# A change to a kernel

A Trainium2 kernel in raw Bass. Each change is traced through the code before it is run; then its result is given, and at the end why.

## The inputs

The reference program's inputs, by name, type and shape:

~~~text
x: float32 [4, 256, 128]
ctx_1024: float32 [4, 1601, 128]
fside_BxSxS2_0: float32 [4, 256, 1601]
mask_Bx1x1xS2_ff0: float32 [4, 1, 1, 1601]
L0_attn_Wqkv: float32 [384, 128]
L0_attn_Wo: float32 [128, 128]
L0_xattn_Wq: float32 [4, 128, 16, 64]
L0_xattn_Wk: float32 [4, 128, 16, 64]
L0_xattn_Wv: float32 [4, 128, 16, 64]
L0_xattn_Wo: float32 [4, 16, 64, 128]
L0_xattn_Wth: float32 [4, 1, 32]
L0_xattn_bth: float32 [4, 32]
L0_xattn_Wto: float32 [4, 32, 1]
L0_xattn_bto: float32 [4, 1]
L0_xattn_Wf1: float32 [4, 128, 512]
L0_xattn_bf1: float32 [4, 512]
L0_xattn_Wf2: float32 [4, 512, 128]
L0_xattn_bf2: float32 [4, 128]
L0_ffn_Wg: float32 [8, 128]
L0_ffn_W1: float32 [8, 256, 128]
L0_ffn_W2: float32 [8, 128, 256]
L0_ffn_W3: float32 [8, 256, 128]
~~~

## The kernel

This version passes the check below. Parts that the changes do not touch are left out, as marked.

~~~python
from contextlib import ExitStack
import concourse.bass as bass
from concourse import mybir
F32 = mybir.dt.float32
F32R = mybir.dt.float32r
ALU = mybir.AluOpType
ACT = mybir.ActivationFunctionType
P = 128
B, S, D, T = 4, 256, 128, 1601
FT = S // P
L, HEADS, HD, HID = 4, 16, 64, 32
STEPS = L * B
PAIRS = HEADS // 2
UNITS = HEADS * FT
TT = -(-T // P)
LAST = T - (TT - 1) * P
TE = T + T % 2
TG = 4
CUT = 1024
FILT, FB = 512, 4
SH, SHD, GH = 16, 8, 4
SG = SH // GH
E, EH, CAP = 8, 256, 128
TOK = B * S
# ... lines 25 to 36 stand in the diff
AT_FINAL = PER_PAIR * (PAIRS - 1 - AHEAD)
AT_FIRST = AT_FINAL + len(flat(FINAL))
AT_SECOND = AT_FIRST + PER_PAIR
TASKS = AT_SECOND + len(flat(SECOND))
# ... lines 41 to 43 left out
NORMS = 2
CHAIN_SA = 3 + 4
CHAIN_STEP = 2 * 4 + 1
def task_number(s, local):
    return OPENED + s * TASKS + local
def opening(emit):
    first = len(START)
# ... lines 51 to 53 left out
def turn_of(s, emit, each_j):
# ... lines 55 to 57 left out
    with each_j(0, (PAIRS - 1 - AHEAD) // 2) as j:
        for half in range(2):
            one(s, 2 * j + AHEAD + half, half, MIDDLE, 2 * PER_PAIR * j + PER_PAIR * half, PER_PAIR * half,
                2 * PER_PAIR * j + PER_PAIR * (half - 1) + qk)
    one(s, PAIRS - 2, 0, MIDDLE, AT_FINAL - PER_PAIR, AT_FINAL - PER_PAIR, AT_FINAL - 2 * PER_PAIR + qk)
    one(s, PAIRS - 1, 1, FINAL, AT_FINAL, AT_FINAL, AT_FINAL - PER_PAIR + qk)
    one(s + 1, 0, 0, MIDDLE, AT_FIRST, AT_FIRST, AT_FINAL + flat(FINAL).index("QK"))
    one(s + 1, 1, 1, SECOND, AT_SECOND, AT_SECOND, AT_FIRST + qk)
# ... lines 66 to 72 stand in the diff
    step, pair = (s, p) if p < PAIRS else (s + 1, p - PAIRS)
    return (step // B * PAIRS + pair) % (L * PAIRS)
def build(nc, d):
    with ExitStack() as ctx:
        def sb(name, shape):
            return ctx.enter_context(nc.sbuf_tensor(name, shape, F32))
        def sem(name):
            return ctx.enter_context(nc.semaphore(name))
        psum = ctx.enter_context(nc.psum_tensor("banks", [P, 8, 512], F32))
        ident = sb("ident", [P, P])
        half = sb("half", [P, 8])
# ... lines 84 to 86 left out
        xs = sb("xs", [P, B, FT, D])
        x_sa = sb("x_sa", [P, B, FT, D])
        dist = sb("dist", [P, 2, FT, T])
        maskb = sb("maskb", [P, T])
        relu = sb("relu", [P, 2, FT, T])
        nb_next = sb("nb_next", [P, FT, T])
        nb_cur = sb("nb_cur", [P, FT, T])
        ctxT = sb("ctxT", [P, 2, 2, TE])
# ... lines 95 to 103 stand in the diff
        bf2 = sb("bf2", [P, D])
        xcur = sb("xcur", [P, FT, D])
        xmid = sb("xmid", [P, FT, D])
        xn = sb("xn", [P, FT, D])
        xnT = sb("xnT", [P, 2, S])
        q_sb = sb("q_sb", [P, 2, S])
# ... lines 110 to 119 stand in the diff
        vv = sb("vv", [P, TILES])
        sd = sb("sd", [P, TILES])
        rs = sb("rs", [P, TILES])
        def sems(*names):
            return [sem(n) for n in names]
# ... lines 125 to 140 stand in the diff
            "sa_pTc", "sa_pv", "sa_on", "sa_oT", "sa_oTc", "sa_y")
        sa_added = sem("sa_added")
        (mo_x, mo_xT, mo_xTc, mo_sc, mo_scc, mo_max, mo_e, mo_w, mo_wT, mo_h, mo_sil, mo_g, mo_y,
         mo_acc, out_ready) = sems(
# ... lines 145 to 148 left out
        sin = flatD1[:, 4 * D:8 * D].rearrange("p (a b) -> p a b", a=FT)
        wqkvT = flatD1[:, 8 * D:11 * D]
        woT = flatD1[:, 11 * D:12 * D]
        cmask = flatD1[:, 12 * D:15 * D]
# ... lines 153 to 159 stand in the diff
        qkT = flatT[:, 1536:2048].rearrange("p (a b) -> p a b", a=2)
        o_sa = flatT[:, 2048:2304].rearrange("p (a b) -> p a b", a=2)
        oT_sa = flatT[:, 2304:2560]
        v_sa = flatT[:, 2560:3072].rearrange("p (i a b) -> p i a b", i=2, a=FT)
# ... lines 164 to 181 left out
        flatP = prob[:, :, :].rearrange("p a b -> p (a b)")
        rooms = ((flatR, 2, 6), (flatP, 0, 3), (flatT, 0, 3), (flatV, 0, 3), (flatC, 0, 3))
        gat = [room[:, i * TOK:(i + 1) * TOK] for room, lo, hi in rooms for i in range(lo, hi)]
        sc8 = flatN[0:E, 0:TOK]
# ... lines 186 to 192 stand in the diff
        wT = sb("wT", [P, TILES, E])
        x_tiles = d["x"].rearrange("b (t p) d -> p b t d", p=P)
        f_tiles = d["fside"].rearrange("b (t p) k -> b p t k", p=P)
        def tiles_of(g):
            return range(4 * g, min(4 * g + 4, TT))
        def rows_of(t):
            return P if t < TT - 1 else LAST
        block = ctx.enter_context(nc.Block())
        def apart(eng):
            eng.sem_inc(carried, 1)
# ... lines 203 to 211 stand in the diff
            for dst, name in ((ident[:], "ident"), (wqkvT, "wqkvT"), (woT, "woT"), (hmask[:], "hmask"),
                              (cmask, "cmask"), (cos, "cos"), (sin, "sin")):
                sp.dma_start(dst, d[name]).then_inc(const_ld, 16)
            for dst, name in ((coef[:, 0], "wth"), (coef[:, 1], "bth"), (negc[:], "wto"), (nbto[:], "bto")):
                sp.dma_start(dst, d[name].to_broadcast(dst.shape)).then_inc(coef_ld, 16)
            sp.dma_start(xs[:], x_tiles).then_inc(x_ld, 16)
            sp.dma_start(maskb[:], d["mask"][0].to_broadcast([P, T])).then_inc(mask_ld, 16)
            sp.dma_start(dist[:, 0], f_tiles[0]).then_inc(dist_ld, 16)
            sp.wait_ge(nmask_done, 1)
            sp.dma_start(maskb[:], d["mask"][1].to_broadcast([P, T])).then_inc(mask_ld, 16)
            for b in range(B):
                if b >= 1:
                    sp.wait_ge(sa_qkv, FT * b)
                sp.dma_start(sa_xT, d["xT"][b]).then_inc(xT_ld, 16)
            sp.wait_ge(x_written, B)
            sp.wait_ge(dist_ld, 16)
# ... lines 228 to 270 stand in the diff
                        sp.dma_start(dist[:, s % 2], f_tiles[(s + 2) % B]).then_inc(dist_ld, 16)
                    elif at == AT_FIRST:
# ... lines 273 to 278 stand in the diff
            sp.wait_ge(mo_x, 1)
            sp.dma_start(wgT, d["wgT"]).then_inc(gate_ld, 16)
            for e in range(2):
                sp.dma_start(w13[:, e], d["wexp"][e, :, 0:2 * EH]).then_inc(exp_ld[e], 16)
            sp.dma_start(w2, d["wexp"][:, :, 2 * EH:3 * EH].rearrange("e p c -> p e c")).then_inc(w2_ld, 16)
            for e in range(2, E):
                sp.wait_ge(mo_h, 4 * (e - 1))
                sp.dma_start(w13[:, e % 2], d["wexp"][e, :, 0:2 * EH]).then_inc(exp_ld[e % 2], 16)
            sp.wait_ge(out_ready, 1)
# ... lines 288 to 297 stand in the diff
            nc.gpsimd.memset(ctxT[:, :, :, T:TE], 0.0)
            nc.gpsimd.memset(half[:], 0.5).then_inc(half_set, 1)
            pool.wait_ge(half_set, 1)
# ... lines 301 to 304 left out
            def split_ctxT(s, parity):
                high, low = ctxT[:, parity, 0, 0:T], ctxT[:, parity, 1, 0:T]
                pool.wait_ge(ctxT_ld, 16 * (s + 1))
                nc.gpsimd.tensor_copy(high.bitcast(F32R), ctxT_in[:]).then_inc(ctxT_high, 1)
                pool.wait_ge(ctxT_high, s + 1)
                nc.gpsimd.tensor_tensor(low.bitcast(F32R), ctxT_in[:], high, ALU.subtract).then_inc(ctxT_split, 1)
# ... lines 311 to 314 left out
            with pool.Fori(0, STEPS) as s:
                pool.wait_ge(scores, 2 * UNITS * s + 2)
# ... lines 317 to 322 left out
        def _(pe):
            mat = nc.tensor.matmul
            def turn(out, in_, k=P):
                return nc.tensor.transpose(out, in_, ident[0:k, 0:k])
            pe.wait_ge(const_ld, 16 * 7)
            def sa_project(b):
                pe.wait_ge(xT_ld, 16 * (b + 1))
                if b is not FIRST_BATCH:
                    pe.wait_ge(sa_scored, 2 * GH * SG * b)
# ... lines 332 to 340 left out
            def sa_head_scores(b, g):
                for h in range(GH):
                    pe.wait_ge(sa_qm, GH * (b * SG + g) + h + 1)
# ... lines 344 to 346 left out
            def sa_outputs(b, g):
                group = b * SG + g
                for h in range(GH):
                    pe.wait_ge(sa_exp, GH * group + h + 1)
                    if h >= 2:
                        pe.wait_ge(sa_pTc, GH * group + h - 1)
# ... lines 353 to 355 left out
                pe.wait_ge(sa_pTc, GH * group + GH)
# ... lines 357 to 367 left out
            def sa_batch(b, more):
# ... lines 369 to 377 left out
                pe.wait_ge(sa_on, (b + 1) * SG)
# ... lines 379 to 386 left out
            sa_project(FIRST_BATCH)
            sa_turn(FIRST_BATCH)
            sa_head_scores(FIRST_BATCH, 0)
# ... lines 390 to 398 stand in the diff
                    for ft in range(FT):
                        last = turn(ps[:, ft * P:(ft + 1) * P], xn[:, ft, :])
                elif kind in ("Q", "Q0"):
                    pe.wait_ge(w_ld[parity], 16 * (s * (PAIRS // 2) + p // 2 + 1))
                    last = mat(ps[:, 0:S], wpair[:, parity, 0, :], xnT[:, 0], start=True, stop=True)
# ... lines 404 to 421 stand in the diff
                    for i in range(2):
                        f = 2 * int(kind[1]) + i
                        last = mat(ps[:, i * S:(i + 1) * S], wf1[:, f * P:(f + 1) * P], xnT[:, 1],
                                   start=True, stop=True)
                else:
                    ft = int(kind[1]) - 2
                    for f in range(FB):
                        last = mat(ps[:, 0:P], hT[:, f, ft * P:(ft + 1) * P], wf2[:, f, :],
                                   start=(f == 0), stop=(f == FB - 1))
                last.then_inc(mm, 1)
            def unit_scores(s, u, k, parity, qk_task, of_step):
                n = s * UNITS + u
                if qk_task is not None:
                    pe.wait_ge(mm_copied, qk_task + 3)
                for c, (lo, hi) in enumerate(((0, CUT), (CUT, TE))):
                    pe.wait_ge(scored, 2 * n + c + 1)
                    for i, a in enumerate(range(lo, hi, 512)):
# ... lines 439 to 495 stand in the diff
            pe.wait_ge(mo_xTc, 1)
            pe.wait_ge(gate_ld, 16)
            for c in range(2):
                last = mat(psum[0:E, 2 + c, :], wgT, x2T[:, c * 512:(c + 1) * 512], start=True, stop=True)
# ... lines 500 to 512 left out
            pe.wait_ge(mo_g, 4 * E)
# ... lines 514 to 530 left out
        def _(act):
            fun = nc.scalar.activation
            def bias_relu(n, buf, slot):
                act.wait_ge(term_done, n + 1)
                fun(relu[:, buf], slot, ACT.Relu, bias=coef[:, 1, bass.ds(n, 1)],
                    scale=coef[:, 0, bass.ds(n, 1)]).then_inc(relu_done, 1)
            act.wait_ge(coef_ld, 16 * 4)
            act.wait_ge(dist_ld, 16)
            def sa_exps(b, g):
                for h in range(GH):
                    for a in range(2):
                        act.wait_ge(sa_scored, 2 * GH * (b * SG + g) + 2 * h + a + 1)
                        part = s_sa[:, g % 2, h, 0:P] if a == 0 else s_sa[:, g % 2, h, P:3 * P]
                        last = fun(part, part, ACT.Exp, scale=-1.0, bias=nm_sa[:, g % 2, a, h:h + 1],
                                   accum_out=rs_sa[:, g % 2, a, h:h + 1])
                    last.then_inc(sa_exp, 1)
            def sa_batch(b, more):
                for g in range(SG):
# ... lines 549 to 551 left out
                    for h in range(GH):
                        act.wait_ge(sa_pT, GH * group + h + 1)
                        fun(pT_sa[:, h, :], psum[:, 4 + h % 2, 0:3 * P], ACT.Copy).then_inc(sa_pTc, 1)
# ... lines 555 to 562 left out
                bias_relu(i, i, dist[:, 0])
            sa_exps(FIRST_BATCH, 0)
# ... lines 565 to 586 stand in the diff
                for k in range(4):
                    u = 4 * p + k
# ... lines 589 to 598 stand in the diff
            act.wait_ge(mo_max, 1)
            fun(ex8, sc8, ACT.Exp, bias=sm8[:, 0:1]).then_inc(mo_e, 1)
            for i in range(4 * E):
# ... lines 602 to 604 left out
                fun(sil[:, i % 2, :], psum[:, HBANKS[i % 4], :], ACT.Silu).then_inc(mo_sil, 1)
        @block.vector
        def _(dve):
            v = nc.vector
            chain = {"base": 0, "n": 0}
            def link(ins):
                chain["n"] += 1
                ins.then_inc(dve_chain, 1)
                dve.wait_ge(dve_chain, chain["base"] + chain["n"])
            def norm_stats(src, width, before):
# ... lines 615 to 621 left out
                v.tensor_scalar(vv[:, 0:width], mv[:, 0:width, 1], before, None, ALU.add).then_inc(var_ready, 1)
# ... lines 623 to 632 left out
            def bias_term(n, buf, first, tiles=range(FT), out=nb_next):
                if 0 in tiles:
                    dve.wait_ge(relu_done, n + 1)
                    dve.wait_ge(term_done, n + 2)
# ... lines 637 to 641 left out
                if FT - 1 in tiles:
                    last.then_inc(term_done, 1)
# ... lines 644 to 647 left out
            dve.wait_ge(mask_ld, 16)
# ... lines 649 to 653 left out
            def sa_rotate(b):
                dve.wait_ge(sa_qkv, FT * (b + 1))
                for ft in range(FT):
                    ps = psum[:, ft, 0:2 * D]
# ... lines 658 to 663 left out
                v.tensor_tensor(qkr, rot1, rot2, ALU.add).then_inc(sa_rope, 1)
            def sa_mask_queries(g):
                for h in range(GH):
                    v.tensor_scalar(qm[:, g % 2, h, :], qkT[:, 0, :], hmask[:, g * GH + h:g * GH + h + 1], None,
                                    ALU.mult).then_inc(sa_qm, 1)
            def sa_mask_scores(b, g):
                for h in range(GH):
                    dve.wait_ge(sa_scores, GH * (b * SG + g) + h + 1)
# ... lines 672 to 683 left out
            def sa_batch(b, more):
                chain["base"], chain["n"] = after_front + b * CHAIN_SA, 0
                for g in range(SG):
# ... lines 687 to 697 left out
                    v.reciprocal(ri_sa[:], rs_sa[:, g % 2]).then_inc(sa_ri, 1)
                    dve.wait_ge(sa_ri, group + 1)
                    lo, hi = g * GH * SHD, (g + 1) * GH * SHD
                    v.tensor_tensor(o_sa[:, :, lo:hi].rearrange("p a (h c) -> p a h c", c=SHD),
                                    psum[:, 7, 0:2 * GH * SHD].rearrange("p (a h c) -> p a h c", a=2, c=SHD),
                                    ri_sa[:].rearrange("p a (h o) -> p a h o", o=1).to_broadcast([P, 2, GH, SHD]),
                                    ALU.mult).then_inc(sa_on, 1)
# ... lines 705 to 707 left out
                v.tensor_copy(oT_sa, psum[:, 6, 0:S]).then_inc(sa_oTc, 1)
# ... lines 709 to 712 left out
                v.memset(tick[:], 0.0).then_inc(sa_added, 1)
# ... lines 714 to 723 left out
            def copy(kind, s, n, bank, p, parity):
                ps = psum[:, bank, :]
                dve.wait_ge(mm, n + 1)
                if kind[0] == "X":
                    last = v.tensor_copy(xnT[:, int(kind == "XN2")], ps[:, 0:S])
                elif kind in ("Q", "Q0"):
                    for h in range(2):
                        k = slice(h * HD, (h + 1) * HD)
                        last = v.tensor_scalar(q_sb[k, h, :], ps[k, 0:S], -float(HD) ** -0.5, None, ALU.mult)
                elif kind in ("QK", "QK0"):
                    high, low = (qk_sb[:, parity, i].rearrange("p h c -> p (h c)") for i in range(2))
# ... lines 735 to 747 stand in the diff
                elif kind[0] == "H":
                    for i in range(2):
                        f = 2 * int(kind[1]) + i
                        last = v.tensor_scalar(hT[:, f, :], ps[:, i * S:(i + 1) * S], bf1[:, f:f + 1], 0.0,
                                               ALU.add, ALU.max)
# ... lines 753 to 782 stand in the diff
                v.tensor_scalar(maskb[:], maskb[:], -1.0, nbto[:, bass.ds(s, 1)], ALU.mult, ALU.add
                                ).then_inc(nmask_done, 1)
                dve.wait_ge(nmask_done, s + 1)
            def pair(s, p, parity, kind, base, odd, qk_task):
                off = 0
                leads = isinstance(p, int) and p == 0
                if leads:
# ... lines 790 to 796 stand in the diff
                    if normed == 1:
                        dve.wait_ge(x_written, s + 2)
                        source = xs[:, (s + 1) % B]
                    elif normed == 2:
                        dve.wait_ge(mm_copied, base + 2)
# ... lines 802 to 808 left out
                    if normed == 2:
                        dve.wait_ge(ffn_ld, 16 * 4 * s)
                        link(v.tensor_tensor(xmid[:], xcur[:],
# ... lines 812 to 823 stand in the diff
            v.tensor_copy(x_sa[:], xs[:]).then_inc(x_kept, 1)
            norm(B, lambda t: xs[:, 0, t, :], FT, 0.0, 1e-6, lambda t: xn[:, t, :], xn_done)
            dve.wait_ge(term_done, HID + 2)
            v.tensor_copy(nb_cur[:], nb_next[:]).then_inc(nb_copied, 1)
# ... lines 828 to 838 left out
            first = B + 1 + NORMS * STEPS
            dve.wait_ge(x_written, B + STEPS)
            dve.wait_ge(dist_ld, 16 * (STEPS + 2))
            dve.wait_ge(relu_done, HID * (STEPS + 1) + 4 * AHEAD)
            dve.wait_ge(x_kept, 1)
            dve.wait_ge(exped, STEPS * UNITS + 4 * AHEAD)
# ... lines 845 to 852 left out
            v.tensor_copy(x2T, psum[:, 0:2, :].rearrange("p a b -> p (a b)")).then_inc(mo_xTc, 1)
# ... lines 854 to 856 left out
            def gate(i):
                dve.wait_ge(mo_sil, i + 1)
                v.tensor_tensor(gat[i // 2][:, i % 2 * 512:(i % 2 + 1) * 512], sil[:, i % 2, :],
                                psum[:, HBANKS[i % 4] + 1, :], ALU.mult).then_inc(mo_g, 1)
            assert 2 * (CAP // 8) == 4 * E
            for r in range(CAP // 8):
                link(v.max(top8[:], work))
                if r == 0:
                    v.tensor_scalar(sm8[:, 0:1], top8[:, 0:1], -1.0, None, ALU.mult).then_inc(mo_max, 1)
                    v.memset(tick[:], 0.0).then_inc(mo_scc, 1)
                gate(2 * r)
                link(v.match_replace(out=work, in_to_replace=top8[:], in_values=work, imm_value=-BIG))
# ... lines 869 to 874 stand in the diff
            v.tensor_scalar(w8, w8, sm8[:, 2:3], None, ALU.mult).then_inc(mo_w, 1)
            dve.wait_ge(mo_wT, 1)
            link(v.tensor_copy(wT[:], psum[:, 6, 0:TILES * E].rearrange("p (t e) -> p t e", e=E)))
            for e in range(E):
# ... lines 879 to 888 left out
            dve.wait_ge(mo_acc, 2 * E)
            norm(first + 2, lambda t: acc[:, t, :], TILES, 1e-5, 0.0, lambda t: yout[:, t, :], out_ready)
def kernel(**inputs):
# ... lines 892 to 894 left out
    def f(name):
        return np.ascontiguousarray(inputs[name])
    x, ctx = f("x"), f("ctx_1024")
# ... lines 898 to 907 stand in the diff
    pos = np.arange(S, dtype=np.float32)
    freq = np.exp(-np.float32(np.log(10000.0)) * np.arange(0, SHD, 2, dtype=np.float32) / np.float32(SHD))
    angle = np.repeat(pos[:, None] * freq[None, :].astype(np.float32), 2, axis=1)
    sign = np.tile(np.array([-1.0, 1.0], np.float32), SHD // 2)
    wide = lambda a: np.tile(a.astype(np.float32), (1, 2 * SH)).reshape(FT, P, 2 * D).transpose(1, 0, 2)
    upper = np.where(np.arange(P)[None, :] > np.arange(P)[:, None], 1e30, 0.0).astype(np.float32)
    cmask = np.concatenate([upper, np.zeros((P, P), np.float32), upper], axis=1)
# ... lines 915 to 923 stand in the diff
        "bto": f("L0_xattn_bto").reshape(L)[steps].reshape(1, -1),
        "wf1": f("L0_xattn_Wf1"), "wf2": f("L0_xattn_Wf2").reshape(L, FB, P, D).transpose(0, 2, 1, 3),
        "bf1": f("L0_xattn_bf1").reshape(L, FB, P).transpose(0, 2, 1), "bf2": f("L0_xattn_bf2").reshape(L, 1, D),
        "wgT": f("L0_ffn_Wg").T,
# ... lines 928 to 937 left out
~~~

## The check

Each version is built for the chip and then run in the instruction-level simulator with its race detector on. The run must end, and the outputs must be finite and agree with the reference within bounds. A version can fail by a data race, a semaphore race, a deadlock, NaN or inf, wrong values, a read of memory that it has not written, or a refusal by the build. The simulator fills memory that was never written with NaN and refuses most reads of bytes that still belong to an earlier tile. The race detector takes semaphore waits and drains, with what follows from them, as order. Queue order serves between TensorE's matmuls and transposes, except in the row-tile case below; on another engine it does not order a compute instruction's write after an earlier compute instruction's read, whatever the distance. It also counts as data races, when nothing orders them, two engines on one PSUM bank and 32-partition quadrant, reads included; two matmuls from different row tiles of one tiling mode into one bank and quadrant; and two Pool instructions in which different Q7 cores both read or both write the same 16 partitions, the cores being counted from each operand's start partition. A wait on an engine's compute instruction covers its earlier compute instructions. Most reads of SBUF or PSUM bytes last written under another tensor's name are refused, padding included.

## Change 1, to the kernel above

~~~diff
--- before.py
+++ after.py
@@ -25,12 +25,18 @@
 TILES = TOK // P
 BIG = 3.0e38
 START = ["XN1", "Q0", "QK0"]
-OPENING = [(None, "VO", "Q"), (None, "QK0"), ("PV",), ("PV",)]
-MIDDLE = [("PV", "VO", "Q"), ("PV", "QK"), ("PV", "OT"), ("PV", "Y")]
-FINAL = [("PV", "VO"), ("PV", "XN1"), ("PV", "Q", "OT"), ("PV", "QK", "Y")]
-SECOND = [("PV", "VO", "Q", "XN2"), ("PV", "QK", "H0"), ("PV", "OT", "H1"), ("PV", "Y", "Y2", "Y3")]
+OPENING = [("Q",), ("QK0",), (), ("PVa",)]
+MIDDLE = [("Q",), ("PVb", "QK"), ("OA", "OB"), ("PVa",)]
+FINAL = [(), ("PVb", "XN1"), ("OA", "OB", "Q"), ("QK", "PVa")]
+SECOND = [("Q", "XN2"), ("PVb", "QK", "H0"), ("OA", "OB", "H1"), ("PVa", "Y2", "Y3")]
 def flat(kind):
-    return [name for slot in kind for name in slot if name]
+    return [name for slot in kind for name in slot]
+GROUPS = 20
+SLOT_AT = (0, 6, 10, 16)
+TURN_AT = ((0, 1, 4, 5), (0, 1, 2, 3), (0, 1, 2, 3), (0, 1, 2, 3))
+VALUE_AT = {0: {2: 2, 3: 3}, 2: {0: 4, 1: 5}}
+def group_number(s, p, k, j):
+    return (s * PAIRS + p) * GROUPS + (SLOT_AT[k] + j - 2)
 AHEAD = 2
 PER_PAIR = len(flat(MIDDLE))
 OPENED = len(START) + len(flat(OPENING)) + PER_PAIR
@@ -66,7 +72,7 @@
 def pair_of(name, p, parity):
     if name in ("Q", "QK", "QK0"):
         return p + 1, 1 - parity
-    if name in ("OT", "Y"):
+    if name in ("OA", "OB", "PVb"):
         return p - 1, 1 - parity
     return p, parity
 def weights_row(s, p):
@@ -95,9 +101,9 @@
         ctxT_in = sb("ctxT_in", [P, T])
         prob = sb("prob", [P, 2, T])
         probT = sb("probT", [P, 2, TT, P])
-        ctxN = sb("ctxN", [P, 2, TT, P])
-        wpair = sb("wpair", [P, 2, 5, P])
-        vo = sb("vo", [P, 2, 2, P])
+        value = sb("value", [P, 2, TT, P])
+        wpair = sb("wpair", [P, 2, 3, P])
+        wo = sb("wo", [P, 2, P])
         wf1 = sb("wf1", [P, FILT])
         wf2 = sb("wf2", [P, FB, D])
         bf1 = sb("bf1", [P, FB])
@@ -110,10 +116,9 @@
         qk_sb = sb("qk_sb", [P, 2, 2, 2, S])
         nmA = sb("nmA", [P, 4])
         nm = sb("nm", [P, 4])
-        rsum = sb("rsum", [P, 4])
+        rsum = sb("rsum", [P, 2, 4])
         rinv = sb("rinv", [P, 4])
-        On = sb("On", [P, 2, 4, P])
-        OT = sb("OT", [P, 4, P])
+        outT = sb("outT", [P, FT, P])
         hT = sb("hT", [P, FB, S])
         bn = sb("bn", [P, TILES, 6])
         mv = sb("mv", [P, TILES, 2])
@@ -125,16 +130,17 @@
         (const_ld, coef_ld, x_ld, xT_ld, out_st) = sems("const_ld", "coef_ld", "x_ld", "xT_ld", "out_st")
         (dist_ld, gate_ld, sa_ri, mo_n, carried) = sems("dist_ld", "gate_ld", "sa_ri", "mo_n", "carried")
         w_ld = sems("w_ld0", "w_ld1")
-        (mask_ld, ctxT_ld, ctxN_ld, ffn_ld) = sems("mask_ld", "ctxT_ld", "ctxN_ld", "ffn_ld")
+        wo_ld = sems("wo_ld0", "wo_ld1")
+        (mask_ld, ctxT_ld, ffn_ld) = sems("mask_ld", "ctxT_ld", "ffn_ld")
         (ctxT_high, ctxT_split, qk_high, x_kept) = sems("ctxT_high", "ctxT_split", "qk_high", "x_kept")
         exp_ld = sems("expert_ld0", "expert_ld1")
         w2_ld = sem("w2_ld")
         (half_set, nmask_done, nb_copied, dve_chain, var_ready, std_ready, x_written,
          xn_done) = sems("half_set", "nmask_done", "nb_copied", "dve_chain", "var_ready",
                          "std_ready", "x_written", "xn_done")
-        (scores, scored, exped, turned, turn_copied, on_done, rinv_done, mm, mm_copied,
+        (scores, scored, exped, turned, turn_copied, rinv_done, mm, mm_copied,
          relu_done, term_done) = sems("scores", "scored", "exped", "turned", "turn_copied",
-                                      "on_done", "rinv_done", "mm", "mm_copied", "relu_done", "term_done")
+                                      "rinv_done", "mm", "mm_copied", "relu_done", "term_done")
         (sa_qkv, sa_rope, sa_turned, sa_qm, sa_scores, sa_scored, sa_exp, sa_pT, sa_pTc,
          sa_pv, sa_on, sa_oT, sa_oTc, sa_y) = sems(
             "sa_qkv", "sa_rope", "sa_turned", "sa_qm", "sa_scores", "sa_scored", "sa_exp", "sa_pT",
@@ -153,7 +159,7 @@
         sa_xT = flatD1[:, 15 * D:17 * D]
         hmask = sb("hmask", [P, SH])
         flatT = probT[:, :, :, :].rearrange("p a b c -> p (a b c)")
-        flatV = ctxN[:, :, :, :].rearrange("p i a b -> p (i a b)")
+        flatV = value[:, :, :, :].rearrange("p i a b -> p (i a b)")
         qkr = flatT[:, 0:512].rearrange("p (a b) -> p a b", a=2)
         rot1 = flatT[:, 512:1024].rearrange("p (a b) -> p a b", a=2)
         rot2 = flatT[:, 1024:1536].rearrange("p (a b) -> p a b", a=2)
@@ -186,7 +192,7 @@
         work = flatN[0:E, TOK:2 * TOK]
         ex8 = flatN[0:E, 2 * TOK:3 * TOK]
         keep = hT[0:E, :, :].rearrange("p a b -> p (a b)")
-        w8 = On[0:E, :, :, :].rearrange("p a b c -> p (a b c)")
+        w8 = ctxT_in[0:E, 0:TOK]
         top8 = sb("top8", [E, 8])
         sm8 = sb("sm8", [E, 4])
         tick = sb("tick", [P, 1])
@@ -203,9 +209,7 @@
         @block.sync
         def _(sp):
             sp.sem_inc(scored, 2)
-            sp.sem_inc(turned, 2 * TG)
             sp.sem_inc(turn_copied, 2)
-            sp.sem_inc(on_done, 4)
             sp.sem_inc(mm_copied, 2)
             sp.sem_inc(term_done, 2)
             sp.sem_inc(sa_added, 1)
@@ -228,43 +232,38 @@
             sp.dma_start(dist[:, 1], f_tiles[1]).then_inc(dist_ld, 16)
             for p in range(2):
                 sp.dma_start(wpair[:, p], d["wpair"][p]).then_inc(w_ld[p], 16)
+                sp.dma_start(wo[:, p], d["wo"][p]).then_inc(wo_ld[p], 16)
             def load_ctxT(s):
                 sp.dma_start(ctxT_in[:], d["ctxT"][s % B]).then_inc(ctxT_ld, 16)
-            def load_ctxN(s, parity):
-                rows = d["ctx"][s % B]
-                whole = (TT - 1) * P
-                sp.dma_start(ctxN[:, parity, 0:TT - 1], rows[0:whole].rearrange("(t p) d -> p t d", p=P)
-                             ).then_inc(ctxN_ld, 16)
-                sp.dma_start(ctxN[0:LAST, parity, TT - 1], rows[whole:T]).then_inc(ctxN_ld, 16)
             def load_ffn(s):
                 layer = s // B % L
                 for dst, name in ((wf1, "wf1"), (wf2, "wf2"), (bf1, "bf1")):
                     sp.dma_start(dst[:], d[name][layer]).then_inc(ffn_ld, 16)
                 sp.dma_start(bf2[:], d["bf2"][layer].to_broadcast([P, D])).then_inc(ffn_ld, 16)
-            def load_weights(s, p, number, half):
+            def load_weights(s, p, half):
+                sp.wait_ge(turned, 4 if isinstance(s, int) and s == 0 and p == 0 else group_number(s, p, 0, 3) + 1)
+                apart(sp)
+                sp.dma_start(wpair[:, half], d["wpair"][weights_row(s, p + 2)]).then_inc(w_ld[half], 16)
+            def load_wo(s, p, number, half):
                 sp.wait_ge(mm, number + 1)
                 apart(sp)
-                sp.dma_start(wpair[:, half], d["wpair"][weights_row(s, p)]).then_inc(w_ld[half], 16)
+                sp.dma_start(wo[:, 1 - half], d["wo"][weights_row(s, p + 1)]).then_inc(wo_ld[1 - half], 16)
             load_ctxT(0)
-            load_ctxN(0, 0)
             load_ffn(0)
             sp.wait_ge(term_done, HID + 3)
             sp.dma_start(maskb[:], d["mask"][2 % B].to_broadcast([P, T])).then_inc(mask_ld, 16)
-            load_weights(0, 2, len(START) + flat(OPENING).index("VO"), 0)
-            load_weights(0, 3, OPENED - PER_PAIR + flat(MIDDLE).index("VO"), 1)
+            load_weights(0, 0, 0)
+            load_weights(0, 1, 1)
+            load_wo(0, 1, OPENED - PER_PAIR + flat(MIDDLE).index("OB"), 1)
             with sp.Fori(0, STEPS) as s:
                 starts = [PER_PAIR * i for i in range(PAIRS - AHEAD)] + [AT_FIRST, AT_SECOND]
                 for i, at in enumerate(starts):
                     name = FINAL if at == AT_FINAL else SECOND if at == AT_SECOND else MIDDLE
-                    load_weights(s, AHEAD + i + 2, task_number(s, at + flat(name).index("VO")), i % 2)
-                    if i == 0:
+                    load_weights(s, AHEAD + i, i % 2)
+                    if at == AT_FINAL:
                         sp.wait_ge(ctxT_split, s + 1)
                         apart(sp)
                         load_ctxT(s + 1)
-                    elif i == 1:
-                        sp.wait_ge(mm, task_number(s, 0))
-                        apart(sp)
-                        load_ctxN(s + 1, (s + 1) % 2)
                     elif i == 2:
                         sp.wait_ge(relu_done, HID * (s + 1))
                         apart(sp)
@@ -273,6 +272,7 @@
                         sp.wait_ge(term_done, HID * (s + 2) + 3)
                         apart(sp)
                         sp.dma_start(maskb[:], d["mask"][(s + 3) % B].to_broadcast([P, T])).then_inc(mask_ld, 16)
+                    load_wo(s, AHEAD + i, task_number(s, at + flat(name).index("OB")), i % 2)
                 sp.wait_ge(x_written, B + s + 1)
                 apart(sp)
                 load_ffn(s + 1)
@@ -288,10 +288,11 @@
             sp.dma_start(d["out"].rearrange("b (t p) d -> p (b t) d", p=P), yout).then_inc(out_st, 16)
             sp.wait_ge(out_st, 16)
             sp.wait_ge(ctxT_ld, 16 * (STEPS + 1))
-            sp.wait_ge(ctxN_ld, 16 * 2 * (STEPS + 1))
             sp.wait_ge(ffn_ld, 16 * 4 * (STEPS + 1))
             for ld in w_ld:
                 sp.wait_ge(ld, 16 * (STEPS * PAIRS // 2 + 2))
+            sp.wait_ge(wo_ld[0], 16 * (STEPS * PAIRS // 2 + 2))
+            sp.wait_ge(wo_ld[1], 16 * (STEPS * PAIRS // 2 + 1))
             sp.wait_ge(mask_ld, 16 * (STEPS + 3))
         @block.gpsimd
         def _(pool):
@@ -390,9 +391,9 @@
             with pe.Fori(0, B - 1) as b:
                 sa_batch(b, True)
             sa_batch(B - 1, False)
-            def task(kind, s, n, bank, p, parity):
+            def task(kind, s, n, bank, p, parity, of_task=None, after_q=False):
                 ps = psum[:, bank, :]
-                pe.wait_ge(mm_copied, n + (2 if kind in ("Q0", "QK0") else 1))
+                pe.wait_ge(mm_copied, n + (2 if kind in ("Q0", "QK0") or after_q else 1))
                 if kind[0] == "X":
                     pe.wait_ge(xn_done, 1 if isinstance(s, int) else
                                NORMS * (s + 1) if kind == "XN1" else NORMS * s + 1)
@@ -404,18 +405,15 @@
                 elif kind in ("QK", "QK0"):
                     last = mat(ps, wpair[:, parity, 1, :], q_sb[:, :, :].rearrange("p h c -> p (h c)"),
                                start=True, stop=True)
-                elif kind == "VO":
-                    last = mat(ps[:, 0:2 * P], wpair[:, parity, 2, :],
-                               wpair[:, parity, 3:5, :].rearrange("p h c -> p (h c)"), start=True, stop=True)
-                elif kind == "OT":
-                    pe.wait_ge(on_done, 4 + s * UNITS + 4 * (p + 1))
-                    for k in range(4):
-                        last = turn(ps[:, k * P:(k + 1) * P], On[:, parity, k, :])
-                elif kind == "Y":
+                elif kind in ("OA", "OB"):
+                    h = int(kind == "OB")
+                    k = slice(h * HD, (h + 1) * HD)
+                    if h == 0:
+                        pe.wait_ge(wo_ld[parity], 16 * (s * (PAIRS // 2) + p // 2 + 1))
+                        pe.wait_ge(mm_copied, of_task + 3)
                     for ft in range(FT):
-                        for h in range(2):
-                            last = mat(ps[:, ft * P:(ft + 1) * P], OT[:, 2 * h + ft, :], vo[:, parity, h, :],
-                                       start=(h == 0), stop=(h == 1))
+                        last = mat(ps[:, ft * P:(ft + 1) * P], outT[k, ft, :], wo[k, parity, :],
+                                   start=True, stop=True)
                 elif kind[0] == "H":
                     if kind == "H0":
                         pe.wait_ge(ffn_ld, 16 * 4 * s)
@@ -439,57 +437,96 @@
                         z = min(a + 512, hi)
                         for part, (qp, cp) in enumerate(((1, 0), (0, 1), (0, 0))):
                             last = mat(psum[:, 2 * c + i, 0:z - a],
-                                       qk_sb[:, parity, qp, k // 2, (k % 2) * P:(k % 2 + 1) * P].bitcast(F32R),
+                                       qk_sb[:, parity, qp, k % 2, (k // 2) * P:(k // 2 + 1) * P].bitcast(F32R),
                                        ctxT[:, of_step, cp, a:z].bitcast(F32R),
                                        start=(part == 0), stop=(part == 2))
                     last.then_inc(scores, 1)
-            def unit_turn(s, u, k, groups):
-                n = s * UNITS + u
+            def unit_turn(s, p, k, groups):
+                buf = (k - 1) % 2
                 for g in groups:
                     if g == 0:
-                        pe.wait_ge(exped, n + 1)
-                    pe.wait_ge(turn_copied, TG * n + g + 1)
+                        pe.wait_ge(exped, s * UNITS + 4 * p + k)
+                    number = group_number(s, p, k, TURN_AT[k][g])
+                    pe.wait_ge(turn_copied, number + 1)
                     for i, t in enumerate(tiles_of(g)):
                         m = rows_of(t)
-                        last = turn(psum[0:m, 4 + g % 2, i * P:(i + 1) * P], prob[:, k % 2, t * P:t * P + m])
+                        last = turn(psum[0:m, 4 + g % 2, i * P:(i + 1) * P], prob[:, buf, t * P:t * P + m])
                     last.then_inc(turned, 1)
-            def unit_pv(s, u, k, number, bank, of_step):
-                n = s * UNITS + u
-                pe.wait_ge(turn_copied, TG * (n + 1) + 2)
-                pe.wait_ge(mm_copied, number + 1)
-                for t in range(TT):
+            def value_tiles(s, number, parity, g):
+                pe.wait_ge(turn_copied, number + 1)
+                for i, t in enumerate(tiles_of(g)):
                     m = rows_of(t)
-                    last = mat(psum[:, bank, 0:P], probT[0:m, k % 2, t, :], ctxN[0:m, of_step, t, :],
-                               start=(t == 0), stop=(t == TT - 1))
-                last.then_inc(mm, 1)
+                    last = mat(psum[0:m, 4 + g % 2, i * P:(i + 1) * P], ctxT_in[:, t * P:t * P + m],
+                               wpair[:, parity, 2, :], start=True, stop=True)
+                last.then_inc(turned, 1)
+            def both_pv(number, bank, parity, tiles):
+                for t in tiles:
+                    m = rows_of(t)
+                    for h in range(2):
+                        last = mat(psum[h * HD:(h + 1) * HD, bank, 0:P], value[0:m, parity, t, h * HD:(h + 1) * HD],
+                                   probT[0:m, h, t, :], start=(t == 0), stop=(t == TT - 1))
+                if TT - 1 in tiles:
+                    last.then_inc(mm, 1)
             def pair(s, p, parity, kind, base, odd, qk_task):
                 off = 0
                 leads = isinstance(p, int) and p == 0
+                pv_task = None
                 for k in range(4):
                     u = 4 * p + k
                     if leads and k == 0:
                         pe.wait_ge(ctxT_split, s + 1)
                     unit_scores(s, u, k, parity, qk_task if k == 0 else None, s % 2)
-                    if kind is not OPENING or k >= 1:
-                        unit_turn(s, u - 1, (k - 1) % 4, (0, 1))
-                    if kind[k][0]:
-                        if leads and k == 2:
-                            pe.wait_ge(ctxN_ld, 32 * (s + 1))
-                        unit_pv(s, u - 2, (k - 2) % 4, base + off, 6 + (odd + off) % 2,
-                                (s + 1) % 2 if leads and k < 2 else s % 2)
+                    names = list(kind[k])
+                    if names and names[0] == "QK" and k == 3:
+                        task("QK", s, base + off, 6 + (odd + off) % 2, *pair_of("QK", p, parity), after_q=True)
                         off += 1
-                    if kind is not OPENING or k >= 1:
-                        unit_turn(s, u - 1, (k - 1) % 4, (2, 3))
-                    for name in kind[k][1:]:
-                        task(name, s, base + off, 6 + (odd + off) % 2, *pair_of(name, p, parity))
+                        names = names[1:]
+                    turns = kind is not OPENING or k >= 1
+                    if names and names[0] in ("PVa", "PVb"):
+                        pv_task = base + off
+                        bank, at = 6 + (odd + off) % 2, pair_of(names[0], p, parity)[1]
+                        pe.wait_ge(mm_copied, pv_task + 1)
+                        slot = k - 1
+                        pe.wait_ge(turn_copied, group_number(s, p, slot, TURN_AT[slot][3]) + 3)
+                        both_pv(pv_task, bank, at, range(0, 8))
+                        unit_turn(s, p, k, (0, 1))
+                        both_pv(pv_task, bank, at, range(8, TT))
+                        unit_turn(s, p, k, (2, 3))
                         off += 1
+                        names = names[1:]
+                    elif turns:
+                        unit_turn(s, p, k, (0, 1))
+                    if k == 0:
+                        for g in (2, 3):
+                            value_tiles(s, g if kind is OPENING else group_number(s, p, 0, VALUE_AT[0][g]), parity, g)
+                        if turns:
+                            unit_turn(s, p, k, (2, 3))
+                    for name in names:
+                        task(name, s, base + off, 6 + (odd + off) % 2, *pair_of(name, p, parity), of_task=pv_task)
+                        off += 1
+                        if name == "OB":
+                            unit_turn(s, p, k, (2, 3))
+                    if k == 2:
+                        if "OB" not in kind[k]:
+                            unit_turn(s, p, k, (2, 3))
+                        if kind is FINAL:
+                            pe.wait_ge(ctxT_ld, 16 * (s + 2))
+                        for g in (0, 1):
+                            value_tiles(s, group_number(s, p, 2, VALUE_AT[2][g]), 1 - parity, g)
+                    elif k == 1 and "PVb" not in kind[k]:
+                        unit_turn(s, p, k, (2, 3))
+            pe.wait_ge(ctxT_ld, 16)
+            pe.wait_ge(w_ld[0], 16)
+            pe.wait_ge(sa_pTc, GH * B * SG)
+            for g in (0, 1):
+                value_tiles(0, g, 0, g)
             for i, name in enumerate(START):
                 task(name, -1, i, 6 + i % 2, PAIRS, 0)
             opening(pair)
             with pe.Fori(0, STEPS) as s:
                 turn_of(s, pair, pe.Fori)
             pe.wait_ge(mo_x, 1)
-            pe.wait_ge(turn_copied, TG * (STEPS * UNITS + 4 * AHEAD - 1) + 2)
+            pe.wait_ge(turn_copied, group_number(STEPS, 1, 3, 3) + 3)
             for t in range(TILES):
                 last = turn(psum[:, t // 4, t % 4 * P:(t % 4 + 1) * P], x2[:, t, :])
             last.then_inc(mo_xT, 1)
@@ -565,22 +602,27 @@
             with act.Fori(0, B - 1) as b:
                 sa_batch(b, True)
             sa_batch(B - 1, False)
-            def unit_exp(s, u, k):
+            def unit_exp(s, u, k, parity):
                 n = s * UNITS + u
                 act.wait_ge(scored, 2 * n + 4)
                 fun(prob[:, k % 2, :], prob[:, k % 2, :], ACT.Exp, scale=-1.0, bias=nm[:, k:k + 1],
-                    accum_out=rsum[:, k:k + 1]).then_inc(exped, 1)
-            def unit_copy(s, u, k, groups):
-                n = s * UNITS + u
+                    accum_out=rsum[:, parity, k:k + 1]).then_inc(exped, 1)
+            def unit_copy(s, p, k, groups):
+                buf = (k - 1) % 2
                 for g in groups:
-                    act.wait_ge(turned, TG * (n + 2) + g + 1)
-                    if g == 0:
-                        act.wait_ge(on_done, n + 3)
+                    act.wait_ge(turned, group_number(s, p, k, TURN_AT[k][g]) + 1)
                     ts = tiles_of(g)
                     m = rows_of(ts[-1])
-                    fun(probT[0:m, k % 2, ts[0]:ts[-1] + 1, :],
+                    fun(probT[0:m, buf, ts[0]:ts[-1] + 1, :],
                         psum[0:m, 4 + g % 2, 0:len(ts) * P].rearrange("p (t q) -> p t q", q=P), ACT.Copy
                         ).then_inc(turn_copied, 1)
+            def value_copy(number, parity, g):
+                act.wait_ge(turned, number + 1)
+                ts = tiles_of(g)
+                m = rows_of(ts[-1])
+                fun(value[0:m, parity, ts[0]:ts[-1] + 1, :],
+                    psum[0:m, 4 + g % 2, 0:len(ts) * P].rearrange("p (t q) -> p t q", q=P), ACT.Copy
+                    ).then_inc(turn_copied, 1)
             def pair(s, p, parity, kind, base, odd, qk_task):
                 if isinstance(p, int) and p == 0:
                     act.wait_ge(dist_ld, 16 * (s + 2))
@@ -589,10 +631,18 @@
                     turned_before = kind is not OPENING or k >= 1
                     bias_relu((s + 1) * HID + u, k % 2, dist[:, (s + 1) % 2])
                     if turned_before:
-                        unit_copy(s, u - 1, (k - 1) % 4, (0, 1))
-                    unit_exp(s, u, k)
+                        unit_copy(s, p, k, (0, 1))
+                    if k == 0:
+                        for g in (2, 3):
+                            value_copy(g if kind is OPENING else group_number(s, p, 0, VALUE_AT[0][g]), parity, g)
+                    unit_exp(s, u, k, parity)
                     if turned_before:
-                        unit_copy(s, u - 1, (k - 1) % 4, (2, 3))
+                        unit_copy(s, p, k, (2, 3))
+                    if k == 2:
+                        for g in (0, 1):
+                            value_copy(group_number(s, p, 2, VALUE_AT[2][g]), 1 - parity, g)
+            for g in (0, 1):
+                value_copy(g, 0, g)
             opening(pair)
             with act.Fori(0, STEPS) as s:
                 turn_of(s, pair, act.Fori)
@@ -735,13 +785,21 @@
                     v.tensor_copy(high.bitcast(F32R), ps).then_inc(qk_high, 1)
                     dve.wait_ge(qk_high, s * PAIRS + p + 1)
                     last = v.tensor_tensor(low.bitcast(F32R), ps, high, ALU.subtract)
-                elif kind == "VO":
-                    last = v.tensor_copy(vo[:, parity], ps[:, 0:2 * P].rearrange("p (h c) -> p h c", h=2))
-                elif kind == "OT":
-                    last = v.tensor_copy(OT[:], ps.rearrange("p (k c) -> p k c", k=4))
-                elif kind == "Y":
-                    before = xs[:, s % B] if isinstance(p, int) and p == 0 else xcur[:]
-                    last = v.tensor_tensor(xcur[:], before, ps[:, 0:S].rearrange("p (a c) -> p a c", a=2), ALU.add)
+                elif kind in ("PVa", "PVb"):
+                    last = v.tensor_copy(outT[:, int(kind == "PVb"), :], ps[:, 0:P])
+                elif kind in ("OA", "OB"):
+                    h = int(kind == "OB")
+                    if h:
+                        dve.wait_ge(mm_copied, n + 2)
+                        apart(dve)
+                    dve.wait_ge(rinv_done, s * PAIRS + p + 1)
+                    apart(dve)
+                    for ft in range(FT):
+                        first = isinstance(p, int) and p == 0 and h == 0
+                        before = xs[:, s % B, ft] if first else xcur[:, ft]
+                        last = v.scalar_tensor_tensor(out=xcur[:, ft], in0=ps[:, ft * P:(ft + 1) * P],
+                                                      scalar=rinv[:, 2 * ft + h:2 * ft + h + 1], in1=before,
+                                                      op0=ALU.mult, op1=ALU.add)
                 elif kind in ("Y2", "Y3"):
                     ft = int(kind[1]) - 2
                     last = v.tensor_tensor(xs[:, (s + B - 1) % B, ft], xmid[:, ft], ps[:, 0:P], ALU.add)
@@ -753,30 +811,24 @@
                 last.then_inc(mm_copied, 1)
                 if kind == "Y3":
                     v.memset(tick[:], 0.0).then_inc(x_written, 1)
-            def unit_add(s, u, k, ends):
-                n = s * UNITS + u
-                dve.wait_ge(turned, TG * (n + 1))
+            def unit_add(s, p, k, opens):
+                n = s * UNITS + 4 * p + k
+                if not opens:
+                    slot, of = ((k - 1), p) if k else (3, p - 1)
+                    dve.wait_ge(turned, group_number(s, of, slot, TURN_AT[slot][3]) + 1)
                 for c, (lo, hi) in enumerate(((0, CUT), (CUT, T))):
                     dve.wait_ge(scores, 2 * n + c + 1)
                     if c == 1:
-                        if ends:
-                            o = (k - 2) % 4
-                            dve.wait_ge(exped, n - 1)
-                            v.reciprocal(rinv[:, o:o + 1], rsum[:, o:o + 1]).then_inc(rinv_done, 1)
                         dve.wait_ge(scored, 2 * n + 3)
                     apart(dve)
                     v.tensor_tensor_reduce(
                         out=prob[:, k % 2, lo:hi],
                         in0=psum[:, 2 * c:2 * c + 2, :].rearrange("p a b -> p (a b)")[:, 0:hi - lo],
-                        in1=nb_cur[:, k % 2, lo:hi], scale=1.0, scalar=BIG if c == 0 else nmA[:, k:k + 1],
+                        in1=nb_cur[:, k // 2, lo:hi], scale=1.0, scalar=BIG if c == 0 else nmA[:, k:k + 1],
                         op0=ALU.add, op1=ALU.min, accum_out=(nmA if c == 0 else nm)[:, k:k + 1]).then_inc(scored, 1)
-            def unit_norm(s, u, k, number, bank, parity):
-                n = s * UNITS + u
-                dve.wait_ge(mm, number + 1)
-                dve.wait_ge(rinv_done, n + 1)
-                v.tensor_scalar(On[:, parity, k, :], psum[:, bank, 0:P], rinv[:, k:k + 1], None, ALU.mult
-                                ).then_inc(mm_copied, 1)
-                v.memset(tick[:], 0.0).then_inc(on_done, 1)
+            def invert_sums(s, p, parity):
+                dve.wait_ge(exped, s * UNITS + 4 * p)
+                v.reciprocal(rinv[:], rsum[:, 1 - parity, :]).then_inc(rinv_done, 1)
             def negate_mask(s):
                 dve.wait_ge(term_done, HID * s + 2)
                 dve.wait_ge(mask_ld, 16 * (s + 1))
@@ -790,7 +842,9 @@
                     negate_mask(s + 1)
                 for k in range(4):
                     u = 4 * p + k
-                    unit_add(s, u, k, kind[k][0] == "PV")
+                    unit_add(s, p, k, kind is OPENING and k == 0)
+                    if k == 1 and kind is not OPENING:
+                        invert_sums(s, p, parity)
                     term = ((s + 1) * HID + u, k % 2, leads and k == 0)
                     out = nb_cur if kind is FINAL and k == 3 else nb_next
                     normed = k == 0 and {id(FINAL): 1, id(SECOND): 2}.get(id(kind), 0)
@@ -812,12 +866,8 @@
                                              bf2[:].rearrange("p (o c) -> p o c", o=1).to_broadcast([P, FT, D]),
                                              ALU.add))
                     for name in kind[k]:
-                        if name == "PV":
-                            unit_norm(s, u - 2, (k - 2) % 4, base + off, 6 + (odd + off) % 2,
-                                      parity if k >= 2 else 1 - parity)
-                        elif name:
-                            copy(name, s, base + off, 6 + (odd + off) % 2, *pair_of(name, p, parity))
-                        off += 1 if name else 0
+                        copy(name, s, base + off, 6 + (odd + off) % 2, *pair_of(name, p, parity))
+                        off += 1
                     bias_term(*term, [1], out)
             chain["base"], chain["n"] = after_sa, 0
             dve.wait_ge(x_written, B)
@@ -869,6 +919,8 @@
                 gate(2 * r + 1)
             link(v.tensor_tensor(keep, work, sc8, ALU.not_equal))
             dve.wait_ge(mo_e, 1)
+            dve.wait_ge(ctxT_ld, 16 * (STEPS + 1))
+            dve.wait_ge(ctxT_split, STEPS + 1)
             link(v.tensor_tensor_reduce(out=w8, in0=ex8, in1=keep, scale=1.0, scalar=0.0, op0=ALU.mult,
                                         op1=ALU.add, accum_out=sm8[:, 1:2]))
             link(v.reciprocal(sm8[:, 2:3], sm8[:, 1:2]))
@@ -898,10 +950,7 @@
     Wq, Wk, Wv, Wo = (f("L0_xattn_W" + c) for c in "qkvo")
     by_pair = lambda w: w.reshape(L, D, PAIRS, P).transpose(0, 2, 1, 3)
     turned = lambda w: w.reshape(L, D, PAIRS, P).transpose(0, 2, 3, 1)
-    wo_apart = np.zeros((L, PAIRS, 2, HD, 2, D), np.float32)
-    for h in range(2):
-        wo_apart[:, :, h, :, h, :] = Wo.reshape(L, PAIRS, 2, HD, D)[:, :, h]
-    wpair = np.concatenate([by_pair(Wq), turned(Wk), turned(Wv), wo_apart.reshape(L, PAIRS, P, 2 * D)], axis=3)
+    wpair = np.concatenate([by_pair(Wq), turned(Wk), by_pair(Wv)], axis=3)
     steps = [s // B % L for s in range(STEPS + 2)]
     W1, W3, W2 = f("L0_ffn_W1"), f("L0_ffn_W3"), f("L0_ffn_W2")
     W2T = W2.transpose(0, 2, 1).reshape(E, 2, P, D).transpose(0, 2, 1, 3).reshape(E, P, 2 * D)
@@ -915,9 +964,9 @@
     hmask = np.where(np.arange(P)[:, None] // SHD == np.arange(SH)[None, :], -float(SHD) ** -0.5, 0.0)
     arrays = {
         "x": x, "xT": x.transpose(0, 2, 1), "fside": f("fside_BxSxS2_0"),
-        "mask": f("mask_Bx1x1xS2_ff0").reshape(B, 1, T), "ctxT": ctx.transpose(0, 2, 1), "ctx": ctx,
+        "mask": f("mask_Bx1x1xS2_ff0").reshape(B, 1, T), "ctxT": ctx.transpose(0, 2, 1),
         "wqkvT": f("L0_attn_Wqkv").T, "woT": f("L0_attn_Wo").T,
-        "wpair": wpair.reshape(L * PAIRS, P, 5, P),
+        "wpair": wpair.reshape(L * PAIRS, P, 3, P), "wo": Wo.reshape(L * PAIRS, P, D),
         "wth": f("L0_xattn_Wth").reshape(L, HID)[steps].reshape(1, -1),
         "bth": f("L0_xattn_bth")[steps].reshape(1, -1),
         "wto": f("L0_xattn_Wto").reshape(L, HID)[steps].reshape(1, -1),
~~~

### Trace

1. Hunks in order.
 - Task tables: VO/OT/Y give way to OA/OB, PV to PVa/PVb. `GROUPS = 20` numbers the transfers through PSUM banks 4 and 5.
 - Buffers: `ctxN` becomes `value`, `wpair` shrinks from 5 to 3 blocks, `wo` and `outT` arrive, `vo`/`On`/`OT` go, and `rsum` gains a parity.
 - Semaphores: `wo_ld` is added; `ctxN_ld` and `on_done` go. The initial `turned` increment goes. `w8` moves to `ctxT_in`.
 - SP: weights are released on `turned`, `wo` on `mm`, and `ctxT` is loaded at AT_FINAL.
 - PE: `value_tiles`, `both_pv`, 64-row OA/OB. ACT: `value_copy`. DVE: `invert_sums`, `scalar_tensor_tensor`. Host arrays are reshaped to match.

2. Task counts and banks. PER_PAIR = 6, OPENING 3, FINAL 7, SECOND 11. So OPENED = 3+3+6 = 12, AT_FINAL = 6·5 = 30, AT_FIRST = 37, AT_SECOND = 43, TASKS = 54. Both OPENED and TASKS are even, so banks 6/7 keep alternating over the Fori. For j = 0, half 0, the qk task is local −6+2 = −4, which is SECOND's index 7, H1. That lies after QK (index 3) and is copied in slot 2, so the wait is stronger than needed and still met. Lines 51 to 53, the body of `opening`, are left out.

3. Group numbers. Before the opening, values 0 and 1 take numbers 0 and 1; opening slot 0 takes 2 and 3. Slot 1 starts at 6−2 = 4, slot 2 at 8 with six groups, slot 3 at 14, and the next pair at 20−2 = 18. PE order in slot 0 is turn 0,1, value 2,3, turn 2,3; in slot 2 it is turn 0–3, value 0,1. ACT copies in the same order. Bank `4 + g % 2` alternates throughout, and `turn_copied >= number + 1` with 2 added at the start means group number−2 is copied: the same bank's last use.

4. Do the `probT` copies overrun PV? PVa in slot 3 reads both buffers; slot 3 then refills buffer (3−1)%2 = 0. PE issues `both_pv(..., range(0, 8))`, then turns 0,1 (tiles 0–7), then the remaining tiles, then turns 2,3. ACT's copy waits on `turned`, which covers the earlier matmuls. PVb in slot 1 also refills buffer 0; slots 0 and 2 refill buffer 1 after a PV has finished. PVa's entry wait is slot 2, j = 3, plus 3: exactly all those groups copied.

5. `value` reuse. Groups 0,1 for pair p+1 are written in slot 2 of pair p; that half was last read by PVb in slot 1, before the `turned` that ACT awaits. Groups 2,3 come in slot 0 and are read from slot 3 on. Could the first `value_copy` hit self-attention bytes still in use? PE waits `ctxT_ld` 16, and SP issues that load only after `sp.wait_ge(x_written, B)`. Banks 4/5 are released by `sa_pTc` at its full count.

6. `ctxT_in` is now read by PE all step. SP at AT_FINAL first runs `load_weights(s, 7, 1)`, which waits for `turned` of pair 7's value group 3, the step's last read. It then waits `ctxT_split` s+1 for Pool's reads. FINAL slot 2 waits `ctxT_ld` 16(s+2) before the next values. No cycle arises, as SP's trigger is slot 0 of that same pair.

7. Weights. `w_ld[0]`: 1 at first, 2 after `load_weights(0, 0, 0)`, four per step; Q of pair p asks s·4+p//2+1. Pair 0 asks 1, pair 2 asks 2, pair 8 asks 4s+5. `wo`: the opening loads pair 2 into half 0; the loop at p = 2 loads pair 3 into half 1. OA for pair −1 of step s+1 asks 4(s+1)+(−1)+1 = 4(s+1), which is pair 7's count. The closing waits, 4·STEPS+2 and 4·STEPS+1, agree.

8. Matmul legality. `both_pv` writes partitions 0–63 and 64–127 of one bank, K of 128 or 65. The Trainium skill's page on PSUM makes zero regions per bank and quadrant, so the two heads' start flags do not clear one another. The row tile is the same for both. OA uses rows 0–63 and OB rows 64–127, but they are adjacent tasks in different banks, and reuse of a bank waits on `mm_copied`. Can OB's `mm` increment stand in for OA's, as they use different row tiles? The Trainium skill's TensorE page gives matmul starts and ends in program order, and the check lets a wait cover earlier instructions.

9. Task dependencies. QK follows Q at distance two in MIDDLE; in FINAL they are adjacent, and `after_q=True` waits n+2, so Q is copied. OA waits `of_task + 3`, PVb copied, which covers PVa. Y2 is index 9 and H1 index 7, so n+1 covers H1. XN1 precedes FINAL's Q by three.

10. DVE hazards. `rinv` is rewritten after OB's read: does anything order this in FINAL, whose slot 0 has no task? `invert_sums` waits `exped` ≥ 32s+4p; unit 3's exp waited for `scored` from a DVE instruction later than the OB copy, so the read is covered. Its count: pair (s,p) makes 8s+p inversions, and OA of pair p−1 asks just that. `rsum` of the other parity is rewritten only after later `scored`.

11. `xcur`: OB reads what OA wrote, after `mm_copied >= n+2`, meaning tasks through OA. OA after the previous OB (five tasks back) is ordered through PE's own wait. In SECOND, `base + 2` gives the norm all eight pairs, and `xmid` is linked before OA overwrites `xcur` in slot 2. XN2 sits between the norm's reads and that OA. The operands are one PSUM input, one SBUF input and an SBUF scalar, all at partition 0: legal.

12. `nb_cur[:, k // 2]`: FINAL slot 3 writes the next bias into it. Does the tile 1 write follow unit 3's reads? The QK copy in that slot waits on `qk_high`, set by a DVE instruction after `unit_add`, before `bias_term(*term, [1], out)`. Tile 0 is read by units 0 and 1, long covered by the `scored` wait. Moving QK to slot 3 of FINAL keeps this order.

13. `prob` rewriting: `unit_add` k waits for slot k−1's last turn, which handles unit k−2, the same buffer. Opening k = 1 asks 4, reached by the four value groups.

14. The tail: PE waits every group's copy, `group_number(STEPS, 1, 3, 3) + 3`, before `x2` turns. `w8` waits `ctxT_ld` and `ctxT_split` at their ends, and PE's reads precede `mo_xT`. Aliases in lines 164 to 181 are left out; nothing printed puts another view on `ctxT_in`.

15. Weighing: no fault was found on the printed lines. The riskiest new access is SP's overwrite of `ctxT_in` while values are formed from it, closed by `load_weights`' wait on `turned` just ahead of it at AT_FINAL. Residual risk lies in the detector's view of OA/OB row tiles and in the left-out lines. The forecast is a pass.

Verdict before the run: it passes the check (chance of passing: 77 in 100).

### Result

The version passed the check. It also gave the right result on a Trainium2 chip.

## Why change 1 passed

A near version failed with a data race:

~~~text
RaceCondition: Single-core race (core 0)
READ(xcur) without proper synchronization with prior op WRITE(xcur) which is DVE instruction #579, but this READ is only synchronized with DVE instructions through #575.
Prior Instruction I-6446 : DVE TensorScalarPtr wait:S[rinv_done]>=1 out=[dt.float32@xcur_set:[[256, 128], [1, 128]]] in=[dt.float32@banks_set+3584:[[4096, 128], [1, 128]], dt.float32@rinv_set:[[4, 128], [1, 1]], dt.float32@xs_set:[[1024, 128], [1, 128]]] op0=AluOpType.mult reverse0=False op1=AluOpType.add reverse1=False apply_transpose=False is_tensor_scalar_addr=False is_scalar_tensor_tensor=True is_tensor_tensor_scan=False negate_second_output=False 
[cut]
~~~

From that version to this one:

~~~diff
--- before.py
+++ after.py
@@ -392,7 +392,7 @@
                 sa_batch(b, True)
             sa_batch(B - 1, False)
-            def task(kind, s, n, bank, p, parity, of_task=None):
+            def task(kind, s, n, bank, p, parity, of_task=None, after_q=False):
                 ps = psum[:, bank, :]
-                pe.wait_ge(mm_copied, n + (2 if kind in ("Q0", "QK0") else 1))
+                pe.wait_ge(mm_copied, n + (2 if kind in ("Q0", "QK0") or after_q else 1))
                 if kind[0] == "X":
                     pe.wait_ge(xn_done, 1 if isinstance(s, int) else
@@ -479,5 +479,5 @@
                     names = list(kind[k])
                     if names and names[0] == "QK" and k == 3:
-                        task("QK", s, base + off, 6 + (odd + off) % 2, *pair_of("QK", p, parity))
+                        task("QK", s, base + off, 6 + (odd + off) % 2, *pair_of("QK", p, parity), after_q=True)
                         off += 1
                         names = names[1:]
@@ -790,5 +790,9 @@
                 elif kind in ("OA", "OB"):
                     h = int(kind == "OB")
+                    if h:
+                        dve.wait_ge(mm_copied, n + 2)
+                        apart(dve)
                     dve.wait_ge(rinv_done, s * PAIRS + p + 1)
+                    apart(dve)
                     for ft in range(FT):
                         first = isinstance(p, int) and p == 0 and h == 0
~~~

The easiest break was `xcur`. The OA copy writes `xcur[:, ft]` on DVE, and the OB copy reads it as `before` in the next task.

The rule, from the check and the message, is that DVE queue order is not enough: the read needs a wait or an explicit drain covering the write. The VectorE skill page likewise says the pipeline drain does not make a same-engine read-after-write safe.

Here `if h: dve.wait_ge(mm_copied, n + 2)` supplies it. `mm_copied` starts at 2 and each copy's last instruction adds 1, so n + 2 means tasks 0 to n−1 are copied, and n−1 is OA. The wait on that instruction covers the `ft` 0 write too.

The near version lacks these lines, keeping only the copy's `mm` wait, which through PE reaches task n−2, and the `rinv_done` wait. Its message names I-6446 as the write: `banks_set+3584` is 7·512, bank 7; `rinv_set` at offset 0 and `xs_set` as input make it OA of pair 0, `ft` 0. The read was ordered only through #575, short of #579. The message is cut before the reader; it is likely OB's `ft` 0 copy. Whether that version misreads on a chip was not run: the same page measured that one intervening DVE op removes the stale read, and OA's `ft` 1 copy intervenes.

The trace in hindsight. The forecast was right, and step 11 decided it: it quotes `mm_copied >= n+2` as covering OA, the line whose absence fails the near version.

Step 11 is false in one count. "OA after the previous OB (five tasks back)" holds from MIDDLE to MIDDLE (4 to 9); from MIDDLE to FINAL it is four (28 to 32), to AT_FIRST seven (33 to 40), to SECOND seven (41 to 48), and to the next step eight (49 to 57). All exceed the two that PE's `n + 1` wait needs, so its conclusion stands.

Step 12 is false in "Moving QK to slot 3 of FINAL": the removed `FINAL` line already has `("PV", "QK", "Y")` as slot 3, so QK did not move; the order it argues still stands.

Step 2 took `qk` as 2, though its definition is left out. Step 14 left aliases in unseen lines. The passing run settles these doubts and step 15's row-tile doubt for the checker; the chip's right result is only that one result.

To carry over. When one DVE accumulation is split into two tasks that update the same buffer, check that the second waits on a semaphore count that includes the first's last write, since queue order on that engine does not make the read safe.
